# A change to a kernel

A Trainium2 kernel in raw Bass. Each change is traced through the code before it is run; then its result is given, and at the end why.

## The inputs

The reference program's inputs, by name, type and shape:

~~~text
x: float32 [6250, 256]
src: int32 [100000]
dst: int32 [100000]
edge_type_8: int32 [100000]
L0_gnn_W1: float32 [256, 128]
L0_gnn_b1: float32 [128]
L0_gnn_W2: float32 [128, 256]
L0_gnn_b2: float32 [256]
L0_ffn_router_w: float32 [8, 256]
L0_ffn_w1: float32 [8, 256, 256]
L0_ffn_b1: float32 [8, 256]
L0_ffn_w2: float32 [8, 256, 256]
L0_ffn_b2: float32 [8, 256]
L1_gnn_W: float32 [8, 256, 256]
L1_gnn_attn_src: float32 [8, 32]
L1_gnn_attn_dst: float32 [8, 32]
L1_ffn_Wr: float32 [256, 8]
L1_ffn_br: float32 [8]
L1_ffn_W1: float32 [8, 256, 512]
L1_ffn_b1: float32 [8, 512]
L1_ffn_W2: float32 [8, 512, 256]
L1_ffn_b2: float32 [8, 256]
L1_ffn_gamma: float32 [256]
L1_ffn_beta: float32 [256]
~~~

## The kernel

This version passes the check below. Parts that the changes do not touch are left out, as marked.

~~~python
from contextlib import ExitStack
import concourse.bass as bass
from concourse import mybir
ALU = mybir.AluOpType
ACT = mybir.ActivationFunctionType
F32 = mybir.dt.float32
BF16 = mybir.dt.bfloat16
F16 = mybir.dt.float16
I32 = mybir.dt.int32
AX = mybir.AxisListType.X
P = 128
NODES = 6250
D = 256
KD = D // P
HID = 128
EDGES = 100000
TYPES = 8
HEADS = 8
HD = D // HEADS
EXPERTS = 8
FF = 512
NT = -(-NODES // P)
NPAD = NT * P
ET = -(-EDGES // P)
STEPS = -(-(ET + NT - 1) // 16) * 16
ETP = ET + 2
SCH = -(-(STEPS + 8) // P)
PSTEPS = SCH * P
TURNS = STEPS // 16
HALVES = ETP // 8
RING = 32
PAD_DST = 1 << 20
ROW = D + HEADS
GT = 7
NG = NT // GT
GH = GT * P // 2
HW = HD + 1
SBS = 16
NSB = STEPS // SBS
RB = 3
LINK = P + 1
RS = NT + 1
SLOTS = (2 * NPAD + EXPERTS * (P - 1)) // P
S0 = RS * EXPERTS
# ... lines 45 to 48 left out
        self.sem = ctx.enter_context(nc.semaphore(name))
        self.base = 0
    def lift(self, engine):
        engine.sem_inc(self.sem, 1)
        self.base = 1
    def after(self, n):
        self.base += n
class Tally:
    def __init__(self, engine, counts, start=0):
        self.engine, self.sem, self.start, self.base, self.n = engine, counts.sem, start, counts.base, 0
    def up(self):
        self.n += 1
        return 1
    def value(self):
        return self.base + self.start + self.n
def load_registers(engine, name, row, start, count, top=None):
    regs = [engine.alloc_register(f"{name}_{engine.engine.name}_{q}") for q in range(count)]
    engine.load(regs, row[0:1, bass.ds(start, count)])
    return regs if top is None else [engine.snap(r, min_val=0, max_val=top) for r in regs]
# ... lines 68 to 87 left out
def gnn_ffn_kernel(nc, x, src, dst, typ, src_e, dst_first, dst_firsts, g_w1, g_b1, g_w2, g_b2, m_rw, m_w1, m_b1,
# ... lines 89 to 91 left out
    def sb(name, shape, dt=F32, where=ctx):
        return where.enter_context(nc.sbuf_tensor(name, shape, dt))
    def sig(name):
        return Count(ctx, nc, name)
    with ctx:
# ... lines 97 to 101 left out
        t_tok = nc.dram_tensor("t_tok", ((EXPERTS * (NT + 1) + 1) * P, D), F32, kind="Internal").ap()
        t_y = nc.dram_tensor("t_y", (SLOTS * P, D), F32, kind="Internal").ap()
# ... lines 104 to 108 left out
        big = sb("big", [P, NT * ROW])
# ... lines 110 to 117 left out
        iota = sb("iota", [P, P])
        ident = sb("ident", [P, P])
        iota8m = sb("iota8m", [P, 8])
        ones = sb("ones", [1, P])
        minus_p = sb("minus_p", [P, 1])
# ... lines 123 to 129 left out
        ps = [psum[:, b, :] for b in range(8)]
        s_in = sig("s_in")
        s_out = sig("s_out")
        s_pool = sig("s_pool")
        s_dve = sig("s_dve")
        s_act = sig("s_act")
        s_pe = sig("s_pe")
        s_row = [sig(f"s_row{j}") for j in range(RB * SBS)]
# ... lines 138 to 184 left out
        with ExitStack() as ph:
# ... lines 186 to 191 left out
            with ExitStack() as dg:
                GW = GT * P
                FT = -(-ETP // P)
# ... lines 195 to 197 left out
                spare = big[:, NT * HID:NT * ROW]
                xn = [spare[:, k * D:(k + 1) * D] for k in range(4)]
                xnt = [spare[:, (4 + k) * D:(5 + k) * D] for k in range(4)]
# ... lines 201 to 210 left out
                before = sb("before", [P, FT], F32, dg)
# ... lines 212 to 219 left out
                found = sb("found", [P, GT, P], BF16, dg)
# ... lines 221 to 223 left out
                shift = sb("shift", [P, NT], F32, dg)
# ... lines 225 to 228 left out
                upto = sb("upto", [P, NT, SCH], F32, dg)
# ... lines 230 to 232 left out
                s_iota, s_const, s_begun, s_tiles, s_count, s_tile_of, s_seen, s_var, s_std, s_shift = (
                    sig(f"s_i_{k}") for k in ("iota", "const", "begun", "tiles", "count", "tile_of", "seen", "var", "std", "shift"))
                s_xn, s_turned, s_even, s_mapped, s_left, s_found, s_before, s_root, s_scaled, s_raw, s_seg, s_table = (
                    sig(f"s_i_{k}") for k in ("xn", "turned", "even", "mapped", "left", "found", "before", "root", "scaled", "raw", "seg", "table"))
                s_level = sig("s_i_level")
                s_first, s_weights, s_line = (sig(f"s_i_{k}") for k in ("first", "weights", "line"))
                s_x = [sig(f"s_i_x{k}") for k in range(NG)]
                vector_steps = []
                with nc.Block() as b:
# ... lines 242 to 282 left out
                    def _(v):
# ... lines 284 to 305 left out
                        def begin(g):
# ... lines 307 to 311 left out
                        def count(g):
# ... lines 313 to 588 left out
            for conv in range(2):
                with nc.Block() as b, ExitStack() as cv:
# ... lines 591 to 623 left out
                    def _(t):
# ... lines 625 to 628 left out
                        with t.Fori(0, TURNS) as i:
                            for h in range(2):
                                slots = load_registers(t, f"r{conv}{h}", slot, i * 16 + 8 * h, 8, RING - 1)
                                last = t.value_load(fetch[0:1, bass.ds(i * 2 + h, 1)], min_val=0, max_val=HALVES - 1)
# ... lines 633 to 650 left out
                    def _(v):
# ... lines 652 to 662 left out
                        with v.Fori(0, TURNS) as i:
                            for h in range(2):
                                v.wait_ge(s_used.sem, s_used.base + i * 16 + 8 * h + 16)
                                build_hot(v, hot[1 - h][:], i * 16 + 8 * h + 8, ps[7][:, 0:P]).then_inc(s_hot.sem, 1)
                                tiles = load_registers(v, f"c{conv}h{h}", nrow, i * 16 + 8 * h, 8, NT - 1)
# ... lines 668 to 676 left out
                for j in range(RING):
                    s_row[j].after(16 * (HALVES // 4 + (j // 8 < HALVES % 4)))
            s_same.after(16 * (2 + HEADS))
            s_in.after(16)
        gcn_rows.close()
        with ExitStack() as mo:
            addr = sb("m_addr", [P, 2, NT], I32, mo)
            share = sb("m_share", [P, 2, NT], F32, mo)
            wt = big[:, 0:KD * TYPES * D].rearrange("p (k c) -> p k c", k=KD)
            b1r = big[:, NT * ROW - 2 * EXPERTS * D:NT * ROW - EXPERTS * D].rearrange("p (e f) -> p e f", e=EXPERTS)
            b2r = big[:, NT * ROW - EXPERTS * D:NT * ROW].rearrange("p (e f) -> p e f", e=EXPERTS)
            wa = sb("a_wa", [P, KD, 2 * TYPES * HEADS], F32, mo)
# ... lines 689 to 695 stand in the diff
                with ExitStack() as ph:
                    rw = sb("m_rws", [P, KD, EXPERTS], F32, ph)
                    b1c = sb("m_b1c", [P, EXPERTS * KD], F32, ph)
                    b1t = sb("m_b1t", [EXPERTS * KD, P], F32, ph)
                    upper = sb("m_upper", [P, P], F32, ph)
                    every = sb("m_every", [P, P], F32, ph)
                    start_of = sb("m_start", [P, EXPERTS], F32, ph)
                    EARLY, RK = 3, P
                    carry0 = sb("m_carry0", [P, EXPERTS * (GT + 1)], F32, ph)
                    zero = sb("m_zero", [P, D], F32, ph)
                    xa = [sb(f"m_xa{k}", [P, HID], F32, ph) for k in range(4)]
                    xat = [sb(f"m_xat{k}", [P, P], F32, ph) for k in range(4)]
                    xn = [sb(f"m_xn{k}", [P, GT, D], F32, ph) for k in range(3)]
                    xnt = [sb(f"m_xnt{k}", [P, D], F32, ph) for k in range(4)]
                    prob, one1, one2, tmp8, rank, mine = (sb(f"m_{k}", [P, GT, EXPERTS], F32, ph)
                                                          for k in ("prob", "one1", "one2", "tmp8", "rank", "mine"))
                    top1, top2, total = (sb(f"m_{k}", [P, GT], F32, ph) for k in ("top1", "top2", "total"))
                    taken = sb("m_taken", [P, EXPERTS, GT + 1], F32, ph)
# ... lines 714 to 732 stand in the diff
                            sp.dma_start(rw[:], m_rw.rearrange("(k p) e -> p k e", p=P)).then_inc(s_in.sem, 16)
                            sp.dma_start(b1c[:], m_b1.rearrange("p e k -> p (e k)")).then_inc(s_in.sem, 16)
                            sp.dma_start(w1[:], m_w1.rearrange("e (k p) f -> p e k f", p=P)).then_inc(s_out.sem, 16)
# ... lines 736 to 758 stand in the diff
                                    g_.wait_ge(s_sent.sem, s_sent.base + g - 1)
                                for j in range(GT):
                                    n = g * GT + j
                                    for k in range(2):
                                        q = g % 2 * 2 * GT + 2 * j + k
                                        g_.indirect_dma_start(out=t_tok, out_offset=bass.IndirectOffsetOnAxis(ap=addr[:, k, n:n + 1], axis=0),
                                                              in_=xn[g % 3][:, j, :], in_offset=None).then_inc(s_row[q].sem, 16)
                            g_.wait_ge(s_end.sem, s_end.base + 1)
                            for e in range(EXPERTS):
                                g_.indirect_dma_start(out=t_tok, out_offset=bass.IndirectOffsetOnAxis(ap=end[:, e:e + 1], axis=0),
                                                      in_=zero[:], in_offset=None).then_inc(s_row[4 * GT + e].sem, 16)
                        @b.scalar
                        def _(a):
# ... lines 772 to 788 left out
                            def flat(g):
# ... lines 790 to 809 left out
                        def _(t):
# ... lines 811 to 820 left out
                            def flip(n):
# ... lines 822 to 824 left out
                                for k in range(KD):
                                    m = t.transpose(ps[4 + n % 2][:, k * P:(k + 1) * P], xn[n // GT % 3][:, n % GT, k * P:(k + 1) * P], ident[:])
                                m.then_inc(s_flip.sem, 1)
                            def logits(n):
                                t.wait_ge(s_flat.sem, s_flat.base + n + 1)
                                if n % GT == 0 and n >= 2 * GT:
                                    t.wait_ge(s_took.sem, s_took.base + n // GT - 1)
                                    t.wait_ge(s_addr.sem, s_addr.base + n // GT - 1)
                                j = n % GT
                                for k in range(KD):
                                    m = t.matmul(ps[6 + n // GT % 2][:, j * EXPERTS:(j + 1) * EXPERTS], xnt[n % 4][:, k * P:(k + 1) * P], rw[:, k, :],
                                                 start=(k == 0), stop=(k == KD - 1))
                                m.then_inc(s_logit.sem, 1)
                            t.wait_ge(s_in.sem, s_in.base + 32)
                            t.transpose(ps[7][0:EXPERTS * KD, 0:P], b1c[:], ident[:]).then_inc(s_count.sem, 1)
# ... lines 840 to 846 stand in the diff
                                if j:
                                    project(j - 1)
                            for g in range(-1, NG):
# ... lines 850 to 862 left out
                                    rank(g)
                                if g + 2 < NG:
                                    for j in range(EARLY, GT):
# ... lines 866 to 873 stand in the diff
                            v.tensor_scalar(upper[:], iota[:], minus_p[:, 0:1], 0.0, ALU.add, ALU.is_ge).then_inc(s_const.sem, 1)
                            v.memset(every[:], 1.0).then_inc(s_const.sem, 1)
                            v.tensor_scalar(start_of[:], iota8m[:], 8.0, float(RS * P), ALU.add, ALU.mult).then_inc(s_const.sem, 1)
# ... lines 877 to 887 stand in the diff
                                    v.wait_ge(s_mapped.sem, s_mapped.base + n + 1)
                                    v.tensor_tensor(xs[:, n, :], xs[:, n, :], ps[2 + n % 2][:, 0:D], ALU.add).then_inc(s_summed.sem, 1)
                                if j:
                                    v.wait_ge(s_summed.sem, s_summed.base + n)
                                    v.bn_stats(bn6[:, n - 1, :], xs[:, n - 1, :]).then_inc(s_stat.sem, 1)
                            def variance(g):
# ... lines 894 to 898 left out
                                v.tensor_tensor(tmp_g, me, mo_, ALU.subtract).then_inc(c.sem, c.up())
# ... lines 900 to 923 left out
                            def route(g):
# ... lines 925 to 949 left out
                                v.tensor_tensor(taken[:, :, 0], upto[:, :, GT], upto[:, :, GT], ALU.max).then_inc(c.sem, c.up())
                                v.wait_ge(c.sem, c.value())
                                v.tensor_tensor_scan(upto[:].rearrange("p e j -> p (e j)"), carry0[:], taken[:].rearrange("p e j -> p (e j)"), 0.0,
                                                     ALU.mult, ALU.add).then_inc(s_sel.sem, 1)
# ... lines 954 to 960 left out
                                v.wait_ge(c.sem, c.value())
                                v.tensor_tensor(share[:, 0, w], top1[:], total[:], ALU.mult).then_inc(c.sem, c.up())
                                v.tensor_tensor(share[:, 1, w], top2[:], total[:], ALU.mult).then_inc(c.sem, c.up())
# ... lines 964 to 969 stand in the diff
                                for k, one in enumerate((one1, one2)):
                                    v.tensor_tensor(one[:], one[:], rank[:], ALU.mult).then_inc(c.sem, c.up())
                                    if more:
                                        first_part(g + 2, 5 + k)
                                    v.wait_ge(c.sem, c.value())
                                    v.tensor_reduce(addrf[:, k, w], one[:], AX, ALU.add).then_inc(c.sem, c.up())
                                v.wait_ge(c.sem, c.value())
                                v.tensor_copy(addr[:, :, w], addrf[:, :, w]).then_inc(s_addr.sem, 1)
# ... lines 978 to 983 left out
                            for g in range(-1, NG):
                                if g + 1 < NG:
                                    normalise(g + 1)
                                if g >= 0:
                                    route(g)
                                elif NG > 1:
# ... lines 990 to 1072 stand in the diff
                                if i == XB:
                                    for m, a in enumerate((a_src, a_dst)):
                                        sp.dma_start(attn[:, m, :], a.rearrange("h d o -> (h d o)").unsqueeze(0).to_broadcast([P, D])).then_inc(s_in.sem, 16)
                                if XB < i <= XB + PIECES:
                                    k, q = divmod(i - XB - 1, PIECES // KD)
# ... lines 1078 to 1085 stand in the diff
                        def _(t):
                            up_of = [t.alloc_register(f"m_up{j}") for j in range(8)]
                            down_of = [t.alloc_register(f"m_down{j}") for j in range(8)]
                            def turn(i):
                                t.wait_ge(s_xin[i % XB].sem, s_xin[i % XB].base + i // XB * 16 + 16)
                                if i >= 2:
                                    t.wait_ge(s_flat.sem, s_flat.base + i - 1)
                                for k in range(KD):
                                    m = t.transpose(ps[i % 2][:, k * P:(k + 1) * P], xin[i % XB][:, k * P:(k + 1) * P], ident[:])
                                m.then_inc(s_turned.sem, 1)
                            def up(i):
                                batch(t, up_of, 1, i)
                                t.wait_ge(s_flat.sem, s_flat.base + i + 1)
                                if i >= 2:
                                    t.wait_ge(s_biased.sem, s_biased.base + i - 1)
                                e = t.snap(up_of[i % 8], min_val=0, max_val=EXPERTS - 1)
                                for k in range(KD):
                                    m = t.matmul(ps[2 + i % 2][:, 0:D], xt[i % 3][:, k * P:(k + 1) * P], w1[:, e, k, :],
                                                 start=(k == 0), stop=(k == KD - 1))
                                m.then_inc(s_up.sem, 1)
                            def flip(i):
                                t.wait_ge(s_gelu.sem, s_gelu.base + i + 1)
                                if i >= 2:
                                    t.wait_ge(s_level.sem, s_level.base + i - 1)
                                for k in range(KD):
                                    m = t.transpose(ps[4 + i % 2][:, k * P:(k + 1) * P], hb[i % 3][:, k * P:(k + 1) * P], ident[:])
                                m.then_inc(s_flipped.sem, 1)
                            def down(i):
                                batch(t, down_of, 1, i)
                                t.wait_ge(s_level.sem, s_level.base + i + 1)
                                if i >= 2:
                                    t.wait_ge(s_y.sem, s_y.base + i - 1)
                                e = t.snap(down_of[i % 8], min_val=0, max_val=EXPERTS - 1)
                                for k in range(KD):
# ... lines 1120 to 1125 stand in the diff
                                if 1 <= i <= SLOTS:
                                    up(i - 1)
                                if 2 <= i <= SLOTS + 1:
                                    flip(i - 2)
                                if i >= 3:
                                    down(i - 3)
                        @b.scalar
                        def _(a):
                            for i in range(SLOTS + 2):
                                if i < SLOTS:
                                    a.wait_ge(s_turned.sem, s_turned.base + i + 1)
                                    if i >= 3:
                                        a.wait_ge(s_up.sem, s_up.base + i - 2)
                                    a.copy(xt[i % 3][:], ps[i % 2][:, 0:D]).then_inc(s_flat.sem, 1)
                                if 1 <= i <= SLOTS:
                                    a.wait_ge(s_biased.sem, s_biased.base + i)
                                    a.activation(hb[(i - 1) % 3][:], hb[(i - 1) % 3][:], ACT.Gelu).then_inc(s_gelu.sem, 1)
                                if i >= 2:
                                    a.wait_ge(s_flipped.sem, s_flipped.base + i - 1)
                                    if i >= 5:
                                        a.wait_ge(s_down.sem, s_down.base + i - 4)
# ... lines 1147 to 1153 stand in the diff
                                batch(v, up_of, 1, i)
                                v.wait_ge(s_up.sem, s_up.base + i + 1)
                                if i >= 3:
                                    v.wait_ge(s_flipped.sem, s_flipped.base + i - 2)
                                e = v.snap(up_of[i % 8], min_val=0, max_val=EXPERTS - 1)
                                v.tensor_tensor(hb[i % 3][:], b1r[:, e, :], ps[2 + i % 2][:, 0:D], ALU.add).then_inc(s_biased.sem, 1)
                            def leave(i):
                                batch(v, down_of, 1, i)
                                v.wait_ge(s_down.sem, s_down.base + i + 1)
                                if i >= YB:
                                    v.wait_ge(s_left_y[i % YB].sem, s_left_y[i % YB].base + i // YB * 16)
                                e = v.snap(down_of[i % 8], min_val=0, max_val=EXPERTS - 1)
# ... lines 1166 to 1172 stand in the diff
                                v.wait_ge(c.sem, c.value())
                                v.tensor_tensor(weighed[:].rearrange("p (r o) -> p r o", r=rs), wt[:, k, w * PIECE:(w + 1) * PIECE].rearrange("p (r o) -> p r o", r=rs),
                                                attn[:, m, :].unsqueeze(1).to_broadcast([P, rs, D]), ALU.mult).then_inc(c.sem, c.up())
                                v.wait_ge(c.sem, c.value())
                                at = m * TYPES * HEADS + w * rs * HEADS
                                v.tensor_reduce(wa[:, k, at:at + rs * HEADS], weighed[:].rearrange("p (q d) -> p q d", d=HD), AX, ALU.add).then_inc(c.sem, c.up())
                            def link(q):
                                if q == 0:
                                    v.memset(joined[:, 0:1], 0.0).then_inc(s_links.sem, 1)
                                    v.tensor_tensor(joined[:, 1:PSTEPS], onward[:, 1:PSTEPS], through[:, 0:PSTEPS - 1], ALU.is_equal).then_inc(s_links.sem, 1)
                                if q == 1:
                                    v.wait_ge(s_links.sem, s_links.base + 2)
                                    v.tensor_tensor(onward[:], onward[:], through[:], ALU.is_equal).then_inc(s_links.sem, 1)
                                if q == 2:
                                    v.wait_ge(s_links.sem, s_links.base + 3)
                                    v.tensor_tensor(through[:], onward[:], joined[:], ALU.mult).then_inc(s_links.sem, 1)
                                if q == 3:
                                    v.wait_ge(s_links.sem, s_links.base + 4)
                                    v.tensor_tensor(onward[:, 0:PSTEPS - 1], onward[:, 0:PSTEPS - 1], joined[:, 1:PSTEPS], ALU.mult).then_inc(s_links.sem, 1)
                                if q == 4:
                                    v.wait_ge(s_links.sem, s_links.base + 5)
                                    v.memset(onward[:].rearrange("a (b j) -> a b j", j=SBS)[:, :, SBS - 1:SBS], 0.0).then_inc(s_links.sem, 1)
                            def readdress(e):
                                v.wait_ge(c.sem, c.value())
# ... lines 1197 to 1202 stand in the diff
                                if i >= 3:
                                    leave(i - 3)
                                if 8 <= i < 13:
# ... lines 1206 to 1221 stand in the diff
            with ExitStack() as ph:
                back = [sb(f"a_back{k}", [P, D], F32, ph) for k in range(CB)]
                stats = sb("a_stats", [P, NT, 6], F32, ph)
                mv = sb("a_mv", [P, NT, 2], F32, ph)
                eps = sb("a_eps", [P, 1], F32, ph)
                xn = [sb(f"a_xn{k}", [P, D], F32, ph) for k in range(3)]
                xnt = [sb(f"a_xnt{k}", [P, D], F32, ph) for k in range(2)]
                rows = [sb(f"a_rows{k}", [P, TYPES, HEADS, HW], F32, ph) for k in range(2)]
                s_comb, s_eps, s_seen, s_spread, s_inv, s_norm = (sig(f"s_p_{k}") for k in ("comb", "eps", "seen", "spread", "inv", "norm"))
                s_turned, s_flat, s_wide, s_left, s_right, s_attn = (
                    sig(f"s_p_{k}") for k in ("turned", "flat", "wide", "left", "right", "attn"))
                with nc.Block() as b:
# ... lines 1234 to 1357 left out
            with ExitStack() as ph:
# ... lines 1359 to 1392 left out
                s_links = [sig(f"s_links{k}") for k in range(3)]
# ... lines 1394 to 1421 left out
                with nc.Block() as b:
# ... lines 1423 to 1433 left out
                    def _(sp):
                        def links(n):
# ... lines 1436 to 1459 left out
                    def _(a):
                        def upright(q):
                            n, h = divmod(q, 2)
                            flat = hott[h][:].rearrange("p s e -> p (s e)")
# ... lines 1464 to 1724 left out
        with ExitStack() as l1:
            recip = sb("a_recip", [P, NT, HEADS], F32, l1)
            with nc.Block() as b:
                @b.vector
                def _(v):
                    c = Tally(v, s_dve)
                    every = acc[:].rearrange("p n (h c) -> p n h c", h=HEADS)
# ... lines 1732 to 1757 left out
        with ExitStack() as ph:
# ... lines 1759 to 1770 left out
            load = sb("f_load", [1, 1, EXPERTS], F32, ph)
# ... lines 1772 to 1777 left out
            xn = [sb(f"f_xn{k}", [P, D], F32, ph) for k in range(2)]
# ... lines 1779 to 1813 left out
            vector_steps = []
# ... lines 1815 to 1996 left out
def kernel(x, src, dst, edge_type_8, L0_gnn_W1, L0_gnn_b1, L0_gnn_W2, L0_gnn_b2, L0_ffn_router_w,
# ... lines 1998 to 2002 left out
    def tiles(a, fill):
        a = np.asarray(a)
        full = np.full((ETP * P,), fill, a.dtype)
# ... lines 2006 to 2035 left out
    for name, a in arrays.items():
        a = np.ascontiguousarray(a)
        feeds[f"in_{name}"] = a
        args.append(nc.dram_tensor(f"in_{name}", a.shape, mybir.dt.from_np(a.dtype), kind="ExternalInput").ap())
# ... lines 2040 to 2043 left out
~~~

## The check

Each version is built for the chip and then run in the instruction-level simulator with its race detector on. The run must end, and the outputs must be finite and agree with the reference within bounds. A version can fail by a data race, a semaphore race, a deadlock, NaN or inf, wrong values, a read of memory that it has not written, or a refusal by the build. The simulator fills memory that was never written with NaN and refuses most reads of bytes that still belong to an earlier tile. The race detector takes semaphore waits and drains, with what follows from them, as order. Queue order serves between TensorE's matmuls and transposes, except in the row-tile case below; on another engine it does not order a compute instruction's write after an earlier compute instruction's read, whatever the distance. It also counts as data races, when nothing orders them, two engines on one PSUM bank and 32-partition quadrant, reads included; two matmuls from different row tiles of one tiling mode into one bank and quadrant; and two Pool instructions in which different Q7 cores both read or both write the same 16 partitions, the cores being counted from each operand's start partition. A wait on an engine's compute instruction covers its earlier compute instructions. Most reads of SBUF or PSUM bytes last written under another tensor's name are refused, padding included.

## Change 1, to the kernel above

~~~diff
--- before.py
+++ after.py
@@ -689,7 +689,7 @@
             with ExitStack() as ex:
                 w1 = sb("m_w1s", [P, EXPERTS, KD, D], F32, ex)
                 w2 = sb("m_w2s", [P, EXPERTS, KD, D], F32, ex)
-                where = sb("m_where", [1, 2, SLOTS], I32, ex)
+                where = sb("m_where", [1, 3, SLOTS], I32, ex)
                 choice = sb("m_choice", [P, 2, NT], F32, ex)
                 addrf = sb("m_addrf", [P, 2, NT], F32, ex)
                 shift = sb("m_shift", [P, EXPERTS], F32, ex)
@@ -714,19 +714,48 @@
                     upto = sb("m_upto", [P, EXPERTS, GT + 1], F32, ph)
                     endf = sb("m_endf", [P, EXPERTS], F32, ph)
                     end = sb("m_end", [P, EXPERTS], I32, ph)
-                    tiles_i = sb("m_tilesi", [P, EXPERTS], I32, ph)
-                    tiles_f = sb("m_tilesf", [P, EXPERTS], F32, ph)
                     ends = sb("m_ends", [P, EXPERTS], F32, ph)
-                    nth_i = sb("m_nthi", [1, SLOTS], I32, ph)
-                    nth = sb("m_nth", [1, SLOTS], F32, ph)
-                    full = sb("m_full", [1, SLOTS, EXPERTS], F32, ph)
-                    whose = sb("m_whose", [1, SLOTS], F32, ph)
-                    begun = sb("m_begun", [1, SLOTS], F32, ph)
+                    LV = NG + 1
+                    count = sb("m_count", [P, LV, EXPERTS], F32, ph)
+                    count_i = sb("m_counti", [P, LV, EXPERTS], I32, ph)
+                    upto_tile = sb("m_uptotile", [P, LV + 1, EXPERTS], F32, ph)
+                    tiles, last, begin, value = (sb(f"m_{k}", [P, LV, EXPERTS], F32, ph) for k in ("tiles", "last", "begin", "value"))
+                    inside, before, each = (sb(f"m_{k}", [P, LV, EXPERTS], F32, ph) for k in ("inside", "before", "each"))
+                    expert_of = sb("m_expert", [P, EXPERTS], F32, ph)
+                    spot = sb("m_spot", [P, 2], F32, ph)
+                    found = sb("m_found", [P, 3], F32, ph)
                     s_evened, s_summed, s_sqrt, s_norm = s_even, s_left, s_std, s_xn
                     s_flip, s_flat, s_logit, s_took, s_exp = s_begun, s_tiles, s_seen, s_found, s_seg
-                    s_sel, s_rank, s_addr, s_sent, s_end, s_nth = s_table, s_raw, s_tile_of, s_shift, s_before, s_level
+                    s_sel, s_rank, s_addr, s_sent, s_end, s_where = s_table, s_raw, s_tile_of, s_shift, s_before, s_level
                     s_stat = s_root
                     vector_steps = []
+                    XB, YB, PIECE = 6, 4, 512
+                    FULL = 2 * NT - EXPERTS + 1
+                    spare = big[:, NT * HID:NT * ROW - 2 * EXPERTS * D]
+                    xin = [sb(f"m_xin{k}", [P, D], F32, ph) for k in range(XB)]
+                    xt = xnt[0:3]
+                    hb = [spare[:, k * D:(k + 1) * D] for k in range(3)]
+                    ht = [xn[(NG - 3) % 3][:, k, :] for k in range(3)]
+                    yb = [xn[(NG - 3) % 3][:, 3 + k, :] for k in range(YB)]
+                    attn = spare[:, 3 * D:5 * D].rearrange("p (m f) -> p m f", m=2)
+                    moved = spare[:, 7 * D:7 * D + 2 * NT].rearrange("p (k n) -> p k n", k=2)
+                    weighed = spare[:, 5 * D:5 * D + PIECE]
+                    s_xin = s_x[0:XB]
+                    s_left_y = [sig(f"s_x_left{k}") for k in range(YB)]
+                    tok_tiles = t_tok.rearrange("(t p) f -> t p f", p=P)
+                    y_tiles = t_y.rearrange("(t p) f -> t p f", p=P)
+                    STORE = XB + 4
+                    PIECES = KD * TYPES * D // PIECE
+                    def batch(engine, regs, table, i):
+                        if i % 8 == 0:
+                            engine.load(regs[0:min(8, SLOTS - i)], where[0:1, table, i:min(i + 8, SLOTS)])
+                    def landed(engine, g):
+                        for j in range(2 * GT):
+                            k = g % 2 * 2 * GT + j
+                            engine.wait_ge(s_row[k].sem, s_row[k].base + g // 2 * 16 + 16)
+                    def zeroed(engine):
+                        for e in range(EXPERTS):
+                            engine.wait_ge(s_row[4 * GT + e].sem, s_row[4 * GT + e].base + 16)
                     with nc.Block() as b:
                         @b.sync
                         def _(sp):
@@ -736,23 +765,16 @@
                             sp.dma_start(w2[:], m_w2.rearrange("e (k p) f -> p e k f", p=P)).then_inc(s_out.sem, 16)
                             sp.dma_start(b2r.rearrange("p e f -> p (e f)"),
                                          m_b2.rearrange("e f -> (e f)").unsqueeze(0).to_broadcast([P, EXPERTS * D])).then_inc(s_out.sem, 16)
-                            sp.wait_ge(s_const.sem, s_const.base + 8)
+                            sp.wait_ge(s_const.sem, s_const.base + 12)
                             sp.dma_start(t_b1.rearrange("a (q p) -> (a q) p", p=P), b1t[:]).then_inc(s_out.sem, 16)
                             sp.dma_start(t_tok[S0 * P:(S0 + 1) * P, :], zero[:]).then_inc(s_out.sem, 16)
                             sp.wait_ge(s_out.sem, s_out.base + 16 * 5)
                             sp.dma_start(b1r.rearrange("p e f -> p (e f)"), t_b1.to_broadcast([P, EXPERTS * D])).then_inc(s_out.sem, 16)
-                            for g in range(NG):
-                                for j in range(2 * GT):
-                                    k = g % 2 * 2 * GT + j
-                                    sp.wait_ge(s_row[k].sem, s_row[k].base + g // 2 * 16 + 16)
+                            for g in range(NG - 2):
+                                landed(sp, g)
                                 sp.sem_inc(s_sent.sem, 1)
-                            for e in range(EXPERTS):
-                                sp.wait_ge(s_row[4 * GT + e].sem, s_row[4 * GT + e].base + 16)
-                            sp.wait_ge(s_out.sem, s_out.base + 16 * 6)
                         @b.gpsimd
                         def _(g_):
-                            g_.iota(nth_i[:], [[1, SLOTS]], base=0, channel_multiplier=0).then_inc(s_nth.sem, 1)
-                            g_.wait_ge(s_nth.sem, s_nth.base + 1)
                             for g in range(NG):
                                 g_.wait_ge(s_addr.sem, s_addr.base + g + 1)
                                 if g >= 2:
@@ -840,7 +862,8 @@
                             def rank(g):
                                 t.wait_ge(s_sel.sem, s_sel.base + g + 1)
                                 t.matmul(ps[7][:, RK:RK + GT * EXPERTS], upper[:], taken[:, :, 1:GT + 1], start=True, stop=False)
-                                t.matmul(ps[7][:, RK:RK + GT * EXPERTS], every[:], upto[:, :, 0:GT], start=False, stop=True).then_inc(s_rank.sem, 1)
+                                t.matmul(ps[7][:, RK:RK + GT * EXPERTS], every[:], upto[:, :, 0:GT], start=False, stop=True)
+                                t.matmul(ps[7][:, RK + GT * EXPERTS:RK + (GT + 1) * EXPERTS], every[:], upto[:, :, GT], start=True, stop=True).then_inc(s_rank.sem, 1)
                             for j in range(GT + 1):
                                 if j < GT:
                                     turn(j)
@@ -866,8 +889,10 @@
                                         if j + 1 < GT:
                                             turn(n + j + 1)
                                         project(n + j)
-                            t.wait_ge(s_addr.sem, s_addr.base + NG)
-                            t.matmul(ps[7][:, 0:EXPERTS], every[:], upto[:, :, GT], start=True, stop=True).then_inc(s_count.sem, 1)
+                            t.wait_ge(s_where.sem, s_where.base + 1)
+                            for k in range(3):
+                                m = t.matmul(ps[6][0:1, k * P:(k + 1) * P], found[:, k:k + 1], ident[:], start=True, stop=True)
+                            m.then_inc(s_count.sem, 1)
                         @b.vector
                         def _(v):
                             c = Tally(v, s_dve)
@@ -877,11 +902,15 @@
                             v.memset(carry0[:], 1.0).then_inc(s_const.sem, 1)
                             v.memset(zero[:], 0.0).then_inc(s_const.sem, 1)
                             v.memset(upto[:], 0.0).then_inc(s_const.sem, 1)
-                            v.wait_ge(s_const.sem, s_const.base + 6)
+                            v.memset(upto_tile[:], 0.0).then_inc(s_const.sem, 1)
+                            v.tensor_scalar(expert_of[:], iota8m[:], 8.0, None, ALU.add).then_inc(s_const.sem, 1)
+                            v.tensor_scalar(spot[:, 0:1], minus_p[:], -1.0, -1.0, ALU.mult, ALU.add).then_inc(s_const.sem, 1)
+                            v.tensor_scalar(spot[:, 1:2], minus_p[:], -1.0, -1.0 - S0, ALU.mult, ALU.add).then_inc(s_const.sem, 1)
+                            v.wait_ge(s_const.sem, s_const.base + 10)
                             v.memset(carry0[:].rearrange("p (e j) -> p e j", e=EXPERTS)[:, :, 0:1], 0.0).then_inc(s_const.sem, 1)
                             v.wait_ge(s_count.sem, s_count.base + 1)
                             v.tensor_copy(b1t[:], ps[7][0:EXPERTS * KD, 0:P]).then_inc(s_const.sem, 1)
-                            v.wait_ge(s_const.sem, s_const.base + 8)
+                            v.wait_ge(s_const.sem, s_const.base + 12)
                             def first_part(g, j):
                                 n = g * GT + j
                                 if j < GT:
@@ -964,6 +993,7 @@
                                 v.wait_ge(s_rank.sem, s_rank.base + g + 1)
                                 v.tensor_tensor(rank[:], ps[7][:, RK:RK + GT * EXPERTS].rearrange("p (e j) -> p j e", e=EXPERTS),
                                                 start_of[:].unsqueeze(1).to_broadcast(wide), ALU.add).then_inc(c.sem, c.up())
+                                v.tensor_copy(count[:, g, :], ps[7][:, RK + GT * EXPERTS:RK + (GT + 1) * EXPERTS]).then_inc(c.sem, c.up())
                                 v.wait_ge(c.sem, c.value())
                                 if more:
                                     first_part(g + 2, 4)
@@ -990,83 +1020,70 @@
                                     for j in range(GT + 1):
                                         first_part(1, j)
                                     variance(1)
+                            v.tensor_tensor(endf[:], count[:, NG - 1, :], start_of[:], ALU.add).then_inc(c.sem, c.up())
+                            v.tensor_scalar(count[:, NG, :], count[:, NG - 1, :], float(P - 1), None, ALU.add).then_inc(c.sem, c.up())
+                            v.wait_ge(c.sem, c.value())
+                            v.tensor_scalar(endf[:], endf[:], minus_p[:, 0:1], -1.0, ALU.subtract, ALU.add).then_inc(c.sem, c.up())
+                            v.tensor_copy(count_i[:], count[:]).then_inc(c.sem, c.up())
+                            v.wait_ge(c.sem, c.value())
+                            v.tensor_copy(end[:], endf[:]).then_inc(s_end.sem, 1)
+                            v.tensor_scalar(count_i[:], count_i[:], 7, None, ALU.arith_shift_right).then_inc(c.sem, c.up())
+                            v.wait_ge(c.sem, c.value())
+                            v.tensor_copy(upto_tile[:, 1:LV + 1, :], count_i[:]).then_inc(c.sem, c.up())
+                            v.wait_ge(c.sem, c.value())
+                            v.tensor_tensor(tiles[:], upto_tile[:, 1:LV + 1, :], upto_tile[:, 0:LV, :], ALU.subtract).then_inc(c.sem, c.up())
+                            v.tensor_tensor_scan(ends[:], every[:, 0:EXPERTS], upto_tile[:, LV, :], 0.0, ALU.mult, ALU.add).then_inc(c.sem, c.up())
+                            v.wait_ge(c.sem, c.value())
+                            v.tensor_tensor_scan(last[:].rearrange("p l e -> p (l e)"), every[:, 0:LV * EXPERTS],
+                                                 tiles[:].rearrange("p l e -> p (l e)"), 0.0, ALU.mult, ALU.add).then_inc(c.sem, c.up())
+                            v.tensor_tensor(shift[:], ends[:], upto_tile[:, LV, :], ALU.subtract).then_inc(c.sem, c.up())
+                            v.wait_ge(c.sem, c.value())
+                            v.tensor_tensor(begin[:], last[:], tiles[:], ALU.subtract).then_inc(c.sem, c.up())
+                            v.scalar_tensor_tensor(shift[:], shift[:], float(P), start_of[:], ALU.mult, ALU.subtract).then_inc(c.sem, c.up())
+                            v.tensor_scalar(before[:], last[:], spot[:, 0:1], None, ALU.is_le).then_inc(c.sem, c.up())
+                            v.wait_ge(c.sem, c.value())
+                            v.tensor_tensor(value[:], upto_tile[:, 0:LV, :], begin[:], ALU.subtract).then_inc(c.sem, c.up())
+                            v.scalar_tensor_tensor(inside[:], begin[:], spot[:, 0:1], before[:], ALU.is_le, ALU.subtract).then_inc(c.sem, c.up())
+                            v.wait_ge(c.sem, c.value())
+                            v.scalar_tensor_tensor(value[:], expert_of[:].unsqueeze(1).to_broadcast([P, LV, EXPERTS]), float(RS), value[:],
+                                                   ALU.mult, ALU.add).then_inc(c.sem, c.up())
+                            v.tensor_tensor(each[:], inside[:], expert_of[:].unsqueeze(1).to_broadcast([P, LV, EXPERTS]), ALU.mult).then_inc(c.sem, c.up())
+                            v.wait_ge(c.sem, c.value())
+                            v.tensor_reduce(found[:, 1:2], each[:].rearrange("p l e -> p (l e)"), AX, ALU.add).then_inc(c.sem, c.up())
+                            v.scalar_tensor_tensor(before[:], value[:], spot[:, 1:2], inside[:], ALU.add, ALU.mult).then_inc(c.sem, c.up())
+                            v.scalar_tensor_tensor(value[:], shift[:].unsqueeze(1).to_broadcast([P, LV, EXPERTS]), 1.0 / P, value[:],
+                                                   ALU.mult, ALU.add).then_inc(c.sem, c.up())
+                            v.wait_ge(c.sem, c.value())
+                            v.tensor_reduce(found[:, 0:1], before[:].rearrange("p l e -> p (l e)"), AX, ALU.add).then_inc(c.sem, c.up())
+                            v.tensor_tensor(value[:], value[:], inside[:], ALU.mult).then_inc(c.sem, c.up())
+                            v.wait_ge(c.sem, c.value())
+                            v.tensor_scalar(found[:, 0:1], found[:, 0:1], float(S0), None, ALU.add).then_inc(c.sem, c.up())
+                            v.tensor_reduce(found[:, 2:3], value[:].rearrange("p l e -> p (l e)"), AX, ALU.add).then_inc(c.sem, c.up())
+                            v.wait_ge(c.sem, c.value())
+                            v.tensor_tensor(found[:, 2:3], found[:, 2:3], spot[:, 0:1], ALU.add).then_inc(s_where.sem, 1)
                             v.wait_ge(s_count.sem, s_count.base + 2)
-                            counts = ps[7][:, 0:EXPERTS]
-                            v.tensor_tensor(endf[:], counts, start_of[:], ALU.add).then_inc(c.sem, c.up())
-                            v.tensor_copy(tiles_i[:], counts).then_inc(c.sem, c.up())
-                            v.wait_ge(c.sem, c.value())
-                            v.tensor_scalar(endf[:], endf[:], minus_p[:, 0:1], -1.0, ALU.subtract, ALU.add).then_inc(c.sem, c.up())
-                            v.tensor_scalar(tiles_i[:], tiles_i[:], P - 1, None, ALU.add).then_inc(c.sem, c.up())
-                            v.wait_ge(c.sem, c.value())
-                            v.tensor_copy(end[:], endf[:]).then_inc(s_end.sem, 1)
-                            v.tensor_scalar(tiles_i[:], tiles_i[:], 7, None, ALU.arith_shift_right).then_inc(c.sem, c.up())
-                            v.wait_ge(c.sem, c.value())
-                            v.tensor_copy(tiles_f[:], tiles_i[:]).then_inc(c.sem, c.up())
-                            v.wait_ge(s_nth.sem, s_nth.base + 1)
-                            v.tensor_copy(nth[:], nth_i[:]).then_inc(c.sem, c.up())
-                            v.wait_ge(c.sem, c.value())
-                            v.tensor_tensor_scan(ends[:], every[:, 0:EXPERTS], tiles_f[:], 0.0, ALU.mult, ALU.add).then_inc(c.sem, c.up())
-                            v.wait_ge(c.sem, c.value())
-                            all_slots = [1, SLOTS, EXPERTS]
-                            v.tensor_tensor(shift[:], ends[:], tiles_f[:], ALU.subtract).then_inc(c.sem, c.up())
-                            v.tensor_tensor(full[:], ends[0:1, :].unsqueeze(1).to_broadcast(all_slots), nth[:].unsqueeze(2).to_broadcast(all_slots),
-                                            ALU.is_le).then_inc(c.sem, c.up())
-                            v.wait_ge(c.sem, c.value())
-                            v.tensor_reduce(whose[:], full[:], AX, ALU.add).then_inc(c.sem, c.up())
-                            v.wait_ge(c.sem, c.value())
-                            v.scalar_tensor_tensor(shift[:], shift[:], float(P), start_of[:], ALU.mult, ALU.subtract).then_inc(c.sem, c.up())
-                            v.tensor_tensor(full[:], full[:], ends[0:1, :].unsqueeze(1).to_broadcast(all_slots), ALU.mult).then_inc(c.sem, c.up())
-                            v.wait_ge(c.sem, c.value())
-                            v.tensor_reduce(begun[:], full[:], AX, ALU.max).then_inc(c.sem, c.up())
-                            v.wait_ge(c.sem, c.value())
-                            v.tensor_tensor(begun[:], nth[:], begun[:], ALU.subtract).then_inc(c.sem, c.up())
-                            v.wait_ge(c.sem, c.value())
-                            v.scalar_tensor_tensor(begun[:], whose[:], float(RS), begun[:], ALU.mult, ALU.add).then_inc(c.sem, c.up())
-                            v.wait_ge(c.sem, c.value())
-                            v.tensor_scalar(whose[:], whose[:], float(EXPERTS - 1), None, ALU.min).then_inc(c.sem, c.up())
-                            v.tensor_scalar(nth[:], begun[:], float(S0), None, ALU.min).then_inc(c.sem, c.up())
-                            v.wait_ge(c.sem, c.value())
-                            v.tensor_copy(where[:, 0, :], nth[:]).then_inc(c.sem, c.up())
-                            v.tensor_copy(where[:, 1, :], whose[:]).then_inc(c.sem, c.up())
-                            v.wait_ge(c.sem, c.value())
+                            v.tensor_copy(where[:], ps[6][0:1, 0:3 * P].rearrange("a (k q) -> a k q", k=3)[:, :, 0:SLOTS]).then_inc(s_where.sem, 1)
+                            v.wait_ge(s_where.sem, s_where.base + 2)
                             vector_steps.append(c.n)
-                    s_dve.after(vector_steps[0])
-                    s_in.after(32)
-                    s_out.after(16 * 6)
-                    for k in range(4 * GT):
-                        s_row[k].after(16 * ((NG + 1 - k // (2 * GT)) // 2))
-                    for e in range(EXPERTS):
-                        s_row[4 * GT + e].after(16)
-                XB, YB, PIECE = 6, 4, 512
-                with ExitStack() as ph:
-                    xin = [sb(f"m_xin{k}", [P, D], F32, ph) for k in range(XB)]
-                    xt = [sb(f"m_xt{k}", [P, D], F32, ph) for k in range(3)]
-                    hb = [sb(f"m_hb{k}", [P, D], F32, ph) for k in range(3)]
-                    ht = [sb(f"m_ht{k}", [P, D], F32, ph) for k in range(3)]
-                    yb = [sb(f"m_yb{k}", [P, D], F32, ph) for k in range(YB)]
-                    attn = sb("m_attn", [P, 2, D], F32, ph)
-                    moved = sb("m_moved", [P, 2, NT], F32, ph)
-                    weighed = sb("m_weighed", [P, PIECE], F32, ph)
-                    s_turned, s_flat, s_up, s_biased, s_gelu, s_flipped, s_level, s_down, s_y, s_links = (
-                        sig(f"s_x_{k}") for k in ("turned", "flat", "up", "biased", "gelu", "flipped", "level", "down", "y", "links"))
-                    s_xin = s_x[0:XB]
-                    s_left_y = [sig(f"s_x_left{k}") for k in range(YB)]
-                    tok_tiles = t_tok.rearrange("(t p) f -> t p f", p=P)
-                    y_tiles = t_y.rearrange("(t p) f -> t p f", p=P)
-                    STORE = XB + 4
-                    PIECES = KD * TYPES * D // PIECE
-                    vector_steps = []
-                    def batch(engine, regs, table, i):
-                        if i % 8 == 0:
-                            engine.load(regs[0:min(8, SLOTS - i)], where[0:1, table, i:min(i + 8, SLOTS)])
-                    with nc.Block() as b:
+                        s_turned, s_flat, s_up, s_biased, s_gelu, s_flipped, s_level, s_down, s_y, s_links = (
+                            sig(f"s_x_{k}") for k in ("turned", "flat", "up", "biased", "gelu", "flipped", "level", "down", "y", "links"))
                         @b.sync
                         def _(sp):
                             from_of = [sp.alloc_register(f"m_from{j}") for j in range(8)]
                             wide = a_wt.rearrange("(k p) r o -> p k (r o)", p=P)
+                            to_of = [sp.alloc_register(f"m_to{j}") for j in range(8)]
+                            sp.wait_ge(s_where.sem, s_where.base + 2)
                             for i in range(SLOTS + STORE):
                                 if i < SLOTS:
                                     batch(sp, from_of, 0, i)
+                                    if i == FULL - 2 * 2 * GT:
+                                        landed(sp, NG - 2)
+                                        sp.sem_inc(s_sent.sem, 1)
+                                    if i == FULL - 2 * GT:
+                                        landed(sp, NG - 1)
+                                        sp.sem_inc(s_sent.sem, 1)
+                                    if i == FULL:
+                                        zeroed(sp)
                                     if i >= XB:
                                         sp.wait_ge(s_turned.sem, s_turned.base + i - XB + 1)
                                     sp.dma_start(xin[i % XB][:], tok_tiles[sp.snap(from_of[i % 8], min_val=0, max_val=S0)]).then_inc(s_xin[i % XB].sem, 16)
@@ -1078,8 +1095,9 @@
                                     sp.dma_start(wt[:, k, q * PIECE:(q + 1) * PIECE], wide[:, k, q * PIECE:(q + 1) * PIECE]).then_inc(s_in.sem, 16)
                                 if i >= STORE:
                                     n = i - STORE
+                                    batch(sp, to_of, 2, n)
                                     sp.wait_ge(s_y.sem, s_y.base + n + 1)
-                                    sp.dma_start(y_tiles[n], yb[n % YB][:]).then_inc(s_left_y[n % YB].sem, 16)
+                                    sp.dma_start(y_tiles[sp.snap(to_of[n % 8], min_val=0, max_val=SLOTS - 1)], yb[n % YB][:]).then_inc(s_left_y[n % YB].sem, 16)
                             for k in range(YB):
                                 sp.wait_ge(s_left_y[k].sem, s_left_y[k].base + 16 * ((SLOTS - k + YB - 1) // YB))
                         @b.tensor
@@ -1120,6 +1138,8 @@
                                     m = t.matmul(ps[6 + i % 2][:, 0:D], ht[i % 3][:, k * P:(k + 1) * P], w2[:, e, k, :],
                                                  start=(k == 0), stop=(k == KD - 1))
                                 m.then_inc(s_down.sem, 1)
+                            t.wait_ge(s_where.sem, s_where.base + 2)
+                            t.wait_ge(s_out.sem, s_out.base + 16 * 6)
                             for i in range(SLOTS + 3):
                                 if i < SLOTS:
                                     turn(i)
@@ -1147,7 +1167,7 @@
                                     a.copy(ht[(i - 2) % 3][:], ps[4 + i % 2][:, 0:D]).then_inc(s_level.sem, 1)
                         @b.vector
                         def _(v):
-                            c = Tally(v, s_dve)
+                            c = Tally(v, s_dve, vector_steps[0])
                             up_of = [v.alloc_register(f"m_dup{j}") for j in range(8)]
                             down_of = [v.alloc_register(f"m_ddown{j}") for j in range(8)]
                             def bias(i):
@@ -1166,7 +1186,7 @@
                                 v.tensor_tensor(yb[i % YB][:], b2r[:, e, :], ps[6 + i % 2][:, 0:D], ALU.add).then_inc(s_y.sem, 1)
                             def scores(q):
                                 if q == 0:
-                                    v.wait_ge(s_in.sem, s_in.base + 16 * (2 + PIECES))
+                                    v.wait_ge(s_in.sem, s_in.base + 32 + 16 * (2 + PIECES))
                                 m, part = divmod(q, PIECES)
                                 k, w = divmod(part, PIECES // KD)
                                 rs = PIECE // D
@@ -1197,6 +1217,7 @@
                                 v.tensor_scalar(moved[:], choice[:], float(e - EXPERTS), shift[:, e:e + 1], ALU.is_equal, ALU.mult).then_inc(c.sem, c.up())
                                 v.wait_ge(c.sem, c.value())
                                 v.tensor_tensor(addrf[:], addrf[:], moved[:], ALU.add).then_inc(c.sem, c.up())
+                            v.wait_ge(s_out.sem, s_out.base + 16 * 6)
                             for i in range(SLOTS + 3):
                                 if 1 <= i <= SLOTS:
                                     bias(i - 1)
@@ -1206,16 +1227,22 @@
                                     link(i - 8)
                                 if 14 <= i < 14 + EXPERTS:
                                     readdress(i - 14)
-                                if i == 14 + EXPERTS:
+                                if i == FULL:
+                                    v.wait_ge(s_sent.sem, s_sent.base + NG)
                                     v.wait_ge(c.sem, c.value())
                                     v.tensor_copy(addr[:], addrf[:]).then_inc(c.sem, c.up())
                                 if 30 <= i < 30 + 2 * PIECES:
                                     scores(i - 30)
                             v.wait_ge(s_links.sem, s_links.base + 6)
                             v.wait_ge(c.sem, c.value())
-                            vector_steps.append(c.n)
-                    s_dve.after(vector_steps[0])
-                    s_in.after(16 * (2 + PIECES))
+                            vector_steps.append(vector_steps[0] + c.n)
+                    s_dve.after(vector_steps[1])
+                    s_in.after(32 + 16 * (2 + PIECES))
+                    s_out.after(16 * 6)
+                    for k in range(4 * GT):
+                        s_row[k].after(16 * ((NG + 1 - k // (2 * GT)) // 2))
+                    for e in range(EXPERTS):
+                        s_row[4 * GT + e].after(16)
             sdst = sb("sdst", [P, NT, TYPES * HEADS], F32, mo)
             QB = TYPES * D // 512
             CB = 4 * GT
~~~

### Trace

1. Hunks in order.
- `where` grows to `[1, 3, SLOTS]`.
- New SBUF tables `count`, `count_i`, `upto_tile`, `tiles`, `last`, `begin`, `value`, `inside`, `before`, `each`, `expert_of`, `spot`, `found`. `s_where` takes the `s_level` semaphore.
- `xt`, `hb`, `ht`, `yb`, `attn`, `moved`, `weighed` become views of `xnt`, `big` and `xn[1]`. `landed` and `zeroed` are new helpers.
- Sync: constant wait 8 becomes 12, and only `NG - 2` groups are awaited. The Pool iota goes.
- `rank` gains a third matmul into `ps[7]`. The tail gains three matmuls into `ps[6]`.
- Vector: four more constants, a `count` copy per group, and a rewritten slot-table section.
- The two Blocks become one. FFN loads wait by slot, stores go to a table-driven tile, and bookkeeping moves to the end.

2. Numbers: NT = 49, GT = 7, NG = 7, LV = 8, SLOTS = 13560 // 128 = 105, RS = 50, S0 = 400, FULL = 98 - 8 + 1 = 91.

3. Constants: `upper`, `every`, `start_of`, `carry0`, `zero`, `upto` make 6. `upto_tile`, `expert_of` and two `spot` columns make 10. The vector wait is 10, the `carry0` memset makes 11 and `b1t` makes 12. Sync waits 12 before it stores `b1t`, so the counts agree.

4. Does the early start read rows of `t_tok` that have not landed? After group g there are 14(g+1) tiles' worth of rows, and eight experts hold back at most 8*127 rows. That leaves at least 14(g+1) - 7 full tiles: 63 for g = 4, 77 for g = 5, 91 for g = 6. Sync waits groups 0 to 4 first, then `landed(sp, NG - 2)` at i = 91 - 28 = 63, `landed(sp, NG - 1)` at 77, `zeroed` at 91. Each threshold equals the lower bound, so slots 0..62 use only landed groups.

5. Is the third rank matmul safe in bank 7? It writes columns 184..191, past the rank's 128..183. Its `start=True` clears bits but no data (the Trainium skill's PSUM page), and the preceding group is complete. `s_rank` now sits on it, and the vector engine waits on that before reading. Odd-group logits also use bank 7, but `t.wait_ge(s_addr.sem, s_addr.base + n // GT - 1)` puts logits of group g+2 after the addresses of group g, hence after the new `count` copy. `upto` is rewritten by the next scan only after the vector engine has waited on `s_rank`.

6. Aliases. `ht` and `yb` lie in `xn[4 % 3]` = `xn[1]`, used by groups 1 and 4. Sync waits for both to land before its first `xin` load, and the scalar copy into `ht` follows through `s_xin`, `s_turned` and `s_flipped`. `xt` reuses `xnt`; the `s_turned` wait covers earlier TensorE reads by logits. `spare` spans 6272..8840, 2568 columns, and `moved` ends at 1792 + 98 = 1890. The views stay in bounds.

7. Is there a cycle through `s_sent`? Pool needs at most 5 (g = 6), which Sync gives before awaiting `s_where`. Sync adds the sixth and seventh at slots 63 and 77, and the vector engine asks for 7 at step 91, before overwriting `addr`. Nothing in steps 0 to 76 needs that overwrite. No cycle appears.

8. Table arithmetic for slot p. `inside` is (begin <= p) - (last <= p), one for exactly one (level, expert), or none past the total. `found[:, 0]` becomes e*50 + previous tiles + p - begin, or 400 when none matches. `found[:, 2]` becomes the packed tile number, or p itself when none matches. `shift / P` is the expert's packed start minus e*RS, exact in fp32. The values are right provided each instruction sees what program order suggests.

9. That proviso needs each vector pair checked. The start: `endf` and `count[:, NG, :]` both read `count[:, NG - 1, :]` and write elsewhere. After a wait, `endf` is updated while `count_i` is written. After another, `end` reads `endf` while `count_i` is shifted in place. No pair clashes.

10. Next: `tiles` and `ends` only read `upto_tile`. `last` and `shift` write distinct buffers. `begin`, the in-place `shift`, and `before` are distinct. Then `value` and `inside` both read `begin`, and `inside` reads `before`. After a wait come `value` in place and `each`, again disjoint.

11. After the next wait come three instructions without a wait between them: `found[:, 1:2]` from `each`; then `v.scalar_tensor_tensor(before[:], value[:], spot[:, 1:2], inside[:], ALU.add, ALU.mult)`; then `v.scalar_tensor_tensor(value[:], shift[:].unsqueeze(1)..., 1.0 / P, value[:], ALU.mult, ALU.add)`. The second reads all 64 columns of `value` and the third writes the same 64 columns on every partition. Does anything order that write after that read? The second increments `c.sem`, but `v.wait_ge(c.sem, c.value())` comes only after the third. No drain or cross-engine wait stands between. The check states that queue order off TensorE does not order a write after an earlier read. The pair is unordered.

12. Could the older `before` contents matter too? `inside` read `before` two waits earlier, so that overwrite is ordered. The removed code took care in the same situation: it put a wait between `begun` reading `whose` and the in-place minimum on `whose`. The gap in step 11 is specific to the new table.

13. Remaining pairs: `found[:, 0:1]` from `before`, with `value` multiplied in place, touch different buffers. `found[:, 0:1]` in place and `found[:, 2:3]` from `value` are different columns. The last add to `found[:, 2:3]` follows a wait. TensorE reads `found` after `s_where` + 1. The `where` copy reads bank 6 after `s_count` + 2, and `down` writes bank 6 only after `s_where` + 2.

14. Two functions per engine, Pool apart, now stand in one Block, and `s_flat` and others are rebound between them. The printed lines do not show how the builder treats that, so it gives no finding. `vector_steps[0]` as a start keeps the second `Tally` aligned with the first count.

15. Weighing: the slot bounds, aliases, semaphore counts and PSUM use hold on the printed lines. The overwrite of `value` right behind its reader has no closing line, is executed once in every run, and does not depend on data. Values might still come out right, but the detector should report the pair. The forecast is a data race on `value` in the vector stream.

Verdict before the run: it fails with a data race (chance of passing: 7 in 100).

### Result

The version passed the check. It also gave the right result on a Trainium2 chip.

## Why change 1 passed

A near version failed with a data race:

~~~text
RaceCondition: Single-core race (core 0)
WRITE(m_addr) without proper synchronization with prior op READ(m_addr) that updates s_row14 to 848, but this WRITE only waited on s_row14 >= 832.
Prior Instruction I-11813 :  PL DMACopy out=[dt.float32@t_tok_set:[[256, 51328], [1, 256]]] in=[dt.float32@m_xn2_set:[[1792, 128], [1, 256]], dt.int32@m_addr_set+35:[[98, 128], [1, 1]], R[Pool_last_index_11811]] queue=qPoolDynamic mode=Copy oob_is_err=True cce_op=AluOpType.bypass single_packet=False ant_dge_precooked=False  update:S[s_row14]+=16
[cut]
~~~

From that version to this one:

~~~diff
--- before.py
+++ after.py
@@ -1079,6 +1079,8 @@
                                     if i == FULL - 2 * 2 * GT:
                                         landed(sp, NG - 2)
+                                        sp.sem_inc(s_sent.sem, 1)
                                     if i == FULL - 2 * GT:
                                         landed(sp, NG - 1)
+                                        sp.sem_inc(s_sent.sem, 1)
                                     if i == FULL:
                                         zeroed(sp)
@@ -1226,5 +1228,6 @@
                                 if 14 <= i < 14 + EXPERTS:
                                     readdress(i - 14)
-                                if i == 14 + EXPERTS:
+                                if i == FULL:
+                                    v.wait_ge(s_sent.sem, s_sent.base + NG)
                                     v.wait_ge(c.sem, c.value())
                                     v.tensor_copy(addr[:], addrf[:]).then_inc(c.sem, c.up())
~~~

The near version broke at the reuse of `addr`. With the two Blocks merged and no further wait, the vector engine could rewrite `addr` while Pool's scatters, which read their offsets from it, may still be in flight.

`if i == FULL:` with `v.wait_ge(s_sent.sem, s_sent.base + NG)` orders that write. Sync makes the sixth and seventh increments only after `landed(sp, NG - 2)` and `landed(sp, NG - 1)`.

The near version lacks both increments and that wait, and copies at `i == 14 + EXPERTS`, step 22. Its message names the pair: I-11813 reads `m_addr_set+35` and raises `s_row14` to 848, while the WRITE had waited only for 832. Column 35 is 5 * 7, the first tile of group 5, and `q` is 14 for `g % 2` of 1. Sync awaits that group only at slot 63. The rule that the message shows is that an engine's overwrite of what an in-flight DMA reads, its offsets included, has to be ordered after that DMA's completion, here by a wait for its completion count; by the DMA page only the full count means that all data has landed.

In the kernel before the change, the first Block's sync stream awaited all groups, and the rewrite stood in the next Block.

The bounds 63, 77 and 91 keep loads behind landed rows. The message does not explain the silence about `value`.

The trace in hindsight. The forecast went wrong. Step 11 called the overwrite of `value` "unordered" and step 15 said that the detector should report it. The printed lines do hold that write after a read without a wait, and the check's stated rule counts it, yet the run reported nothing. The two disagree, and no message says why. For the chip, the Trainium skill's TensorE page calls the vector queue strict FIFO and its measured stale cases on the VectorE page are reads after writes, which this pair is not. The trace treated the checker's rule as settling the outcome.

Step 7 quoted no line and treated the `s_sent` wait only as a possible cycle. It never asked what the wait protects: Pool's `indirect_dma_start` with `ap=addr[:, k, n:n + 1]` against `v.tensor_copy(addr[:], addrf[:])`. That is the pair that the near version's message names. The numbers in steps 2, 4 and 6 recount correctly.

To carry over. When a change merges two Blocks, check each buffer that in-flight indirect DMAs read for offsets and a later step overwrites, and confirm that the writer waits, directly or through a relayed count, for the last group's completion.
